# Reordering of the cross-attention pipeline: row-max chunks, value products, the max transpose and value copies

A Trainium2 kernel in raw Bass, reviewed for correctness before it was run.

## The reference

~~~python
import numpy as np
import jax
import jax.numpy as jnp
def _softmax(x, axis=-1):
    return jax.nn.softmax(x, axis=axis)
def _gelu(x):
    return jax.nn.gelu(x, approximate=True)
def _silu(x):
    return jax.nn.silu(x)
def _sigmoid(x):
    return jax.nn.sigmoid(x)
def _layernorm(x, axis=-1, eps=1e-05):
    m = jnp.mean(x, axis=axis, keepdims=True)
    v = jnp.var(x, axis=axis, keepdims=True)
    return (x - m) / jnp.sqrt(v + eps)
def _scatter_add(tgt, idx, src, axis=0):
    return tgt.at[idx].add(src)
def _segment_sum(src, seg, n):
    return jax.ops.segment_sum(src, seg, n)
kernel_name = 'mk_decoder_postln_d1_seqx_r8_0e14db'
def setup_inputs(seed: int=0):
    np.random.seed(seed)
    _w = jnp.asarray
    def _rec_inputs():
        import jax
        import jax.numpy as jnp
        _rk = jax.random.key(seed)
        x = 7.22e-05 + 1 * jax.random.normal(jax.random.fold_in(_rk, 1), (32, 56, 128), jnp.float32)
        _lenS = 56 - jax.random.randint(jax.random.fold_in(_rk, 7), (32,), 0, max(1, 56 // 4) + 1, jnp.int32)
        _lenS2 = 1500 - jax.random.randint(jax.random.fold_in(_rk, 8), (32,), 0, max(1, 1500 // 4) + 1, jnp.int32)
        _ctx_1024P = jax.random.normal(jax.random.fold_in(_rk, 11), (32, 16, 128), jnp.float32)
        _ctx_1024c = jax.random.dirichlet(jax.random.fold_in(_rk, 511), 0.3 * jnp.ones((16,), jnp.float32), (32, 1500))
        _ctx_1024t = jnp.einsum('bsk,bkd->bsd', _ctx_1024c, _ctx_1024P)
        _ctx_1024t = _ctx_1024t * jax.lax.rsqrt(jnp.mean(jnp.square(_ctx_1024t)) + 1e-12) * 0.953939
        ctx_1024 = 4.13588e-05 + 0.999923 * (_ctx_1024t + 0.3 * jax.random.normal(jax.random.fold_in(_rk, 611), (32, 1500, 128), jnp.float32))
        return (x, ctx_1024)
    x, ctx_1024 = _rec_inputs()
    def _L0_attn_setup():
        import jax, jax.numpy as jnp
        import numpy as np
        B, T, C = (8, 256, 128)
        key = jax.random.key(seed)
        ks = jax.random.split(key, 5)
        s_in = 1.0 / np.sqrt(C)
        s3 = 1.0 / np.sqrt(3 * C)
        return {'x': jax.random.normal(ks[0], (B, T, C), dtype=jnp.float32), 'w_attn': jax.random.normal(ks[1], (C, 3 * C), dtype=jnp.float32) * s_in, 'b_attn': jnp.zeros((3 * C,), dtype=jnp.float32), 'w_proj': jax.random.normal(ks[2], (C, C), dtype=jnp.float32) * s_in, 'b_proj': jnp.zeros((C,), dtype=jnp.float32)}
    _L0_attn_all = _L0_attn_setup()
    _L0_attn_in = {k: v for k, v in _L0_attn_all.items() if k in ('w_attn', 'b_attn', 'w_proj', 'b_proj')}
    del _L0_attn_all
    def _L0_xattn_setup():
        import math
        import jax, jax.numpy as jnp
        import numpy as np
        NUM_BUCKETS = 32
        MAX_DISTANCE = 128
        NUM_HEADS = 16
        def _relative_position_bucket_bidirectional(relative_position):
            nb = NUM_BUCKETS // 2
            buckets = (relative_position > 0).astype(jnp.int32) * nb
            rp = jnp.abs(relative_position)
            max_exact = nb // 2
            is_small = rp < max_exact
            rp_safe = jnp.maximum(rp, 1)
            large = max_exact + (jnp.log(rp_safe.astype(jnp.float32) / max_exact) / math.log(MAX_DISTANCE / max_exact) * (nb - max_exact)).astype(jnp.int32)
            large = jnp.minimum(large, nb - 1)
            return buckets + jnp.where(is_small, rp, large)
        def compute_bias(rel_bias, tgt_len, src_len):
            ctx = jnp.arange(tgt_len)[:, None]
            mem = jnp.arange(src_len)[None, :]
            buckets = _relative_position_bucket_bidirectional(mem - ctx)
            values = rel_bias[buckets]
            return jnp.transpose(values, (2, 0, 1))[None]
        key = jax.random.key(seed)
        ks = jax.random.split(key, 7)
        B, S, D = (4, 256, 128)
        s = 1.0 / math.sqrt(D)
        return {'query_states': jax.random.normal(ks[0], (B, S, D), jnp.float32), 'key_value_states': jax.random.normal(ks[1], (B, S, D), jnp.float32), 'wq': jax.random.normal(ks[2], (D, D), jnp.float32) * s, 'wk': jax.random.normal(ks[3], (D, D), jnp.float32) * s, 'wv': jax.random.normal(ks[4], (D, D), jnp.float32) * s, 'wo': jax.random.normal(ks[5], (D, D), jnp.float32) * s, 'rel_bias': jax.random.normal(ks[6], (NUM_BUCKETS, NUM_HEADS), jnp.float32)}
    _L0_xattn_all = _L0_xattn_setup()
    _L0_xattn_in = {k: v for k, v in _L0_xattn_all.items() if k in ('wq', 'wk', 'wv', 'wo', 'rel_bias')}
    del _L0_xattn_all
    def _L0_ffn_setup():
        import jax, jax.numpy as jnp
        import numpy as np
        D_IN, D_HID = (128, 512)
        def _ternary(key, shape):
            return jax.random.randint(key, shape, -1, 2).astype(jnp.float32)
        def _tlin(x, w, s):
            return jnp.einsum('bsi,oi->bso', x, w) * s
        key = jax.random.key(seed)
        ks = jax.random.split(key, 12)
        inv = lambda fan: 1.0 / np.sqrt(fan).astype(np.float32)
        return {'x': jax.random.normal(ks[0], (4, 256, D_IN), dtype=jnp.float32), 'w1_w': _ternary(ks[1], (D_HID, D_IN)), 'w1_s': jax.random.uniform(ks[2], (D_HID,), dtype=jnp.float32) * inv(D_IN), 'w2_w': _ternary(ks[3], (D_HID, D_IN)), 'w2_s': jax.random.uniform(ks[4], (D_HID,), dtype=jnp.float32) * inv(D_IN), 'h1_w': _ternary(ks[5], (D_HID, D_HID)), 'h1_s': jax.random.uniform(ks[6], (D_HID,), dtype=jnp.float32) * inv(D_HID), 'h2_w': _ternary(ks[7], (D_HID, D_HID)), 'h2_s': jax.random.uniform(ks[8], (D_HID,), dtype=jnp.float32) * inv(D_HID), 'w3_w': _ternary(ks[9], (D_IN, D_HID)), 'w3_s': jax.random.uniform(ks[10], (D_IN,), dtype=jnp.float32) * inv(D_HID)}
    _L0_ffn_all = _L0_ffn_setup()
    _L0_ffn_in = {k: v for k, v in _L0_ffn_all.items() if k in ('w1_w', 'w1_s', 'w2_w', 'w2_s', 'h1_w', 'h1_s', 'h2_w', 'h2_s', 'w3_w', 'w3_s')}
    del _L0_ffn_all
    return {'x': x, 'ctx_1024': ctx_1024, 'L0_attn_w_attn': _L0_attn_in['w_attn'], 'L0_attn_b_attn': _L0_attn_in['b_attn'], 'L0_attn_w_proj': _L0_attn_in['w_proj'], 'L0_attn_b_proj': _L0_attn_in['b_proj'], 'L0_xattn_wq': _L0_xattn_in['wq'], 'L0_xattn_wk': _L0_xattn_in['wk'], 'L0_xattn_wv': _L0_xattn_in['wv'], 'L0_xattn_wo': _L0_xattn_in['wo'], 'L0_xattn_rel_bias': _L0_xattn_in['rel_bias'], 'L0_ffn_w1_w': _L0_ffn_in['w1_w'], 'L0_ffn_w1_s': _L0_ffn_in['w1_s'], 'L0_ffn_w2_w': _L0_ffn_in['w2_w'], 'L0_ffn_w2_s': _L0_ffn_in['w2_s'], 'L0_ffn_h1_w': _L0_ffn_in['h1_w'], 'L0_ffn_h1_s': _L0_ffn_in['h1_s'], 'L0_ffn_h2_w': _L0_ffn_in['h2_w'], 'L0_ffn_h2_s': _L0_ffn_in['h2_s'], 'L0_ffn_w3_w': _L0_ffn_in['w3_w'], 'L0_ffn_w3_s': _L0_ffn_in['w3_s']}
def reference(x, ctx_1024, L0_attn_w_attn, L0_attn_b_attn, L0_attn_w_proj, L0_attn_b_proj, L0_xattn_wq, L0_xattn_wk, L0_xattn_wv, L0_xattn_wo, L0_xattn_rel_bias, L0_ffn_w1_w, L0_ffn_w1_s, L0_ffn_w2_w, L0_ffn_w2_s, L0_ffn_h1_w, L0_ffn_h1_s, L0_ffn_h2_w, L0_ffn_h2_s, L0_ffn_w3_w, L0_ffn_w3_s):
    import jax
    import jax.numpy as jnp
    def _L0_attn_ref(x, w_attn, b_attn, w_proj, b_proj):
        import jax, jax.numpy as jnp
        import numpy as np
        B, T, C = (8, 256, 128)
        Bv, Tv, Cv = x.shape
        qkv = x @ w_attn + b_attn
        q, k, v = jnp.split(qkv, 3, axis=-1)
        mask = jnp.where(jnp.tril(jnp.ones((Tv, Tv), dtype=jnp.bool_)), 0.0, -10000000000.0)
        attn = jnp.einsum('btc,bsc->bts', q, k) / jnp.sqrt(jnp.float32(Cv)) + mask
        attn = jax.nn.softmax(attn, axis=-1)
        out = jnp.einsum('bts,bsc->btc', attn, v)
        return out @ w_proj + b_proj
    def _L0_xattn_ref(query_states, key_value_states, wq, wk, wv, wo, rel_bias):
        import math
        import jax, jax.numpy as jnp
        import numpy as np
        NUM_BUCKETS = 32
        MAX_DISTANCE = 128
        NUM_HEADS = 16
        def _relative_position_bucket_bidirectional(relative_position):
            nb = NUM_BUCKETS // 2
            buckets = (relative_position > 0).astype(jnp.int32) * nb
            rp = jnp.abs(relative_position)
            max_exact = nb // 2
            is_small = rp < max_exact
            rp_safe = jnp.maximum(rp, 1)
            large = max_exact + (jnp.log(rp_safe.astype(jnp.float32) / max_exact) / math.log(MAX_DISTANCE / max_exact) * (nb - max_exact)).astype(jnp.int32)
            large = jnp.minimum(large, nb - 1)
            return buckets + jnp.where(is_small, rp, large)
        def compute_bias(rel_bias, tgt_len, src_len):
            ctx = jnp.arange(tgt_len)[:, None]
            mem = jnp.arange(src_len)[None, :]
            buckets = _relative_position_bucket_bidirectional(mem - ctx)
            values = rel_bias[buckets]
            return jnp.transpose(values, (2, 0, 1))[None]
        B, T, D = query_states.shape
        S = key_value_states.shape[1]
        H = NUM_HEADS
        dh = D // H
        def shape(x, L):
            return jnp.transpose(x.reshape(B, L, H, dh), (0, 2, 1, 3))
        q = shape(query_states @ wq, T)
        k = shape(key_value_states @ wk, S)
        v = shape(key_value_states @ wv, S)
        bias = compute_bias(rel_bias, T, S)
        scores = jnp.einsum('bhtd,bhsd->bhts', q, k) + bias
        weights = jax.nn.softmax(scores, axis=-1)
        attn = jnp.einsum('bhts,bhsd->bhtd', weights, v)
        attn = jnp.transpose(attn, (0, 2, 1, 3)).reshape(B, T, D)
        return attn @ wo
    def _L0_ffn_ref(x, w1_w, w1_s, w2_w, w2_s, h1_w, h1_s, h2_w, h2_s, w3_w, w3_s):
        import jax, jax.numpy as jnp
        import numpy as np
        D_IN, D_HID = (128, 512)
        def _ternary(key, shape):
            return jax.random.randint(key, shape, -1, 2).astype(jnp.float32)
        def _tlin(x, w, s):
            return jnp.einsum('bsi,oi->bso', x, w) * s
        h = jax.nn.silu(_tlin(x, w1_w, w1_s)) * _tlin(x, w2_w, w2_s)
        h = jax.nn.gelu(_tlin(h, h1_w, h1_s), approximate=False)
        h = jax.nn.gelu(_tlin(h, h2_w, h2_s), approximate=False)
        return _tlin(h, w3_w, w3_s)
    x = _layernorm(x + _L0_attn_ref(x, L0_attn_w_attn, L0_attn_b_attn, L0_attn_w_proj, L0_attn_b_proj), axis=-1)
    x = _layernorm(x + _L0_xattn_ref(x, ctx_1024, L0_xattn_wq, L0_xattn_wk, L0_xattn_wv, L0_xattn_wo, L0_xattn_rel_bias), axis=-1)
    x = _layernorm(x + _L0_ffn_ref(x, L0_ffn_w1_w, L0_ffn_w1_s, L0_ffn_w2_w, L0_ffn_w2_s, L0_ffn_h1_w, L0_ffn_h1_s, L0_ffn_h2_w, L0_ffn_h2_s, L0_ffn_w3_w, L0_ffn_w3_s), axis=-1)
    return x
_drawn_inputs = setup_inputs
def setup_inputs(seed=0):
    import zlib
    import numpy as np
    out = dict(_drawn_inputs(seed))
    spreads = {'L0_attn_b_attn': (0.0, 0.1), 'L0_attn_b_proj': (0.0, 0.1)}
    factors = {'L0_ffn_w1_w': 8.0,
     'L0_ffn_w1_s': 8.0,
     'L0_ffn_w2_w': 8.0,
     'L0_ffn_w2_s': 8.0,
     'L0_ffn_h1_w': 8.0,
     'L0_ffn_h1_s': 8.0,
     'L0_ffn_h2_w': 8.0,
     'L0_ffn_h2_s': 8.0,
     'L0_ffn_w3_w': 8.0,
     'L0_ffn_w3_s': 8.0}
    for name, (base, spread) in spreads.items():
        noise = np.random.default_rng([zlib.crc32(name.encode()), seed]).standard_normal(out[name].shape)
        drawn = base * np.exp(spread * noise) if base else spread * noise
        out[name] = jnp.asarray(drawn.astype(out[name].dtype))
    for name, factor in factors.items():
        out[name] = (out[name] * factor).astype(out[name].dtype)
    return out
~~~

## The kernel before

This version passed the check below.

Parts that the change does not touch are left out, as marked.

~~~python
from contextlib import ExitStack
import numpy as np
import concourse.bass as bass
from concourse import mybir
F32 = mybir.dt.float32
BF16 = mybir.dt.bfloat16
ALU = mybir.AluOpType
ACT = mybir.ActivationFunctionType
AX = mybir.AxisListType
B, T, C, S = 32, 56, 128, 1500
H, DH = 16, 8
HID = 512
P = 128
EPS = 1e-5
TOK = B * T
GB = 8
NG = B // GB
GT = GB * T
TT = 2 * T
NTG = GT // TT
PAIRS = H // 2
SLOTS = 6
KPART = (0, 1, 2, 0, 1, 0)
QPART = (0, 0, 0, 1, 1, 2)
STEP = SLOTS + 1
LANES = 2 * DH
M_ROW = STEP * LANES - 1
AUG = M_ROW + 3
HT = H * T
HALF = HT // 2
ST = -(-S // P)
CH = 500
NCH = S // CH
BOUND = (0, S - 2 * 512, S - 512, S)
FIRST_CH = BOUND[1]
RING = 3
SA_K = 2
SPARE = 2
Q_LOAD = 16 * SLOTS
BODY = 6
HEAD_START = 8
NEAR = 146
URANGE = NEAR + T - 1
VG = 6
A_COLS, B_COLS = 3 * T, 2 * T
PIECES = 5
E_RING = 4
ST_BANKS, MAX_BANKS = 3, 3
MASKED = -10000000000.0
LOWEST = -3.0e38
TWO_ONES = float(np.array([0x3F803F80], np.uint32).view(np.float32)[0])
def st_rows(j):
    return min(P, S - j * P)
class Shared:
    pass
def stack_rows(slot, first=0, lanes=LANES):
    return slice(STEP * first + slot, STEP * (first + lanes - 1) + slot + 1, STEP)
def stack_k(sp, d, m, u, signal, part=None):
    r = u % RING
    for slot, i in enumerate(KPART):
        if part is not None and i != part:
            continue
        sp.dma_start(m.kst[stack_rows(slot), r, :, :],
# ... lines 64 to 76 left out
def max_scores(nc, m, dst, r, c, p):
    lo, hi = BOUND[c], BOUND[c + 1]
    return nc.tensor.matmul(dst[0:TT, 0:hi - lo], m.qst[0:M_ROW, r, p, :], m.kst[0:M_ROW, r, p, lo:hi],
                            start=True, stop=True)
def reduce_scores(nc, m, src, r, c, p):
    if c == 0:
        return nc.vector.tensor_tensor_reduce(
            out=m.near_out[:, p % MAX_BANKS, :], in0=src[0:TT, 0:FIRST_CH], in1=m.near_nat[:, p, :],
            scale=1.0, scalar=LOWEST, op0=ALU.add, op1=ALU.max, accum_out=m.cmax[:, r, 0, p:p + 1])
    return nc.vector.tensor_reduce(m.cmax[:, r, c, p:p + 1], src[0:TT, 0:BOUND[c + 1] - BOUND[c]], AX.X, ALU.max)
def self_attention_block(nc, d, m):
    with ExitStack() as ctx:
        sem = lambda n: ctx.enter_context(nc.semaphore("sa_" + n))
        sb = lambda n, sh, dt=F32: ctx.enter_context(nc.sbuf_tensor(n, sh, dt))
# ... lines 91 to 110 left out
        ps = ctx.enter_context(nc.psum_tensor("sa_ps", [P, 8, 512], F32))
# ... lines 112 to 122 left out
        K_AT, K_BANK = {1: 0, 5: 1}, (6, 2)
        NEAR_AT = {7: 0, 8: 1}
# ... lines 125 to 131 left out
        NIN, NLD = 16 * 4, 16 * 5
# ... lines 133 to 205 left out
        def _(pe):
            pe.wait_ge(s_ur, 32)
            nc.tensor.matmul(ps[0:H, 5, 0:URANGE], rel[:, :], onehot[:, :], start=True, stop=True).then_inc(s_u, 1)
            for g, st in schedule((5, 1, 3, 4, 0, 2, 6)):
                if st == "start" and g in K_AT:
                    n = K_AT[g]
                    pe.wait_ge(s_wk, 16)
# ... lines 213 to 215 left out
                    for c in range(NCH):
                        if n and c == 0:
                            pe.wait_ge(s_kf, 3 * n)
                        if c == 2:
# ... lines 220 to 224 left out
                if (g, st) == (1, "start"):
                    pe.wait_ge(s_ld, NLD)
                if st == "start" and g in NEAR_AT:
                    i = NEAR_AT[g]
                    pe.wait_ge(s_un, 32)
# ... lines 230 to 261 left out
                if st == 2:
                    pe.wait_ge(s_p, g + 1)
                    if g:
                        pe.wait_ge(s_pte, g)
                    else:
                        pe.wait_ge(s_ue, 1)
                    for b in range(GB):
                        mm = nc.tensor.transpose(ps[0:T, 5, b * T:(b + 1) * T], sc[:, g, b, :], m.ident[0:T, 0:T])
                    mm.then_inc(s_pt, 1)
                if st == 3:
                    pe.wait_ge(s_pte, g + 1)
                    pe.wait_ge(s_ve, g + 1)
                    if g:
                        pe.wait_ge(s_oe, g)
                    else:
                        pe.wait_ge(s_kf, 3)
                    for b in range(GB):
# ... lines 279 to 303 left out
        def _(act):
# ... lines 305 to 308 left out
            for g, st in schedule((5, 3, 1, "pt", 4, 0, 6)):
                if st == "start" and g in NEAR_AT:
                    i = NEAR_AT[g]
                    cols = slice(i * 4 * TT, (i + 1) * 4 * TT)
                    act.wait_ge(s_nt, i + 1)
                    nc.scalar.copy(m.near_t0[:, cols], ps[:, 2, 0:4 * TT]).then_inc(s_nte, 1)
                    nc.scalar.copy(m.near_t1[:, cols], ps[0:NEAR - P, 3, 0:4 * TT]).then_inc(s_nte, 1)
                if st == "start" and g in K_AT:
                    n = K_AT[g]
                    if n:
# ... lines 319 to 412 left out
                    ins.then_inc(s_x1, 1)
                if st == 6:
                    q = lambda i: qpart[:, i, g * GT:(g + 1) * GT]
                    dve.wait_ge(s_q1, g + 1)
                    nc.vector.tensor_tensor(qrest[:, g, :], ps[:, 0, 0:GT], q(0), ALU.subtract).then_inc(s_qr, 1)
                    dve.wait_ge(s_qr, g + 1)
                    link(nc.vector.tensor_copy(q(1), qrest[:, g, :]))
                    nc.vector.tensor_tensor(q(2), qrest[:, g, :], q(1), ALU.subtract).then_inc(s_q3, 1)
def cross_attention_block(nc, d, m):
    with ExitStack() as ctx:
        sem = lambda n: ctx.enter_context(nc.semaphore("ca_" + n))
        sb = lambda n, sh, dt=F32: ctx.enter_context(nc.sbuf_tensor(n, sh, dt))
        wk, wv, sel, ctxt = m.wk, m.wv, m.sel, m.ctxt
        k_left, kpart = sb("k_left", [C, S]), sb("kpart", [C, 3, S], BF16)
        e_sb = sb("e_sb", [P, E_RING, HT])
        nm3, nmp, ident_b = sb("nm3", [TT, 3, PAIRS], BF16), sb("nmp", [3 * PAIRS, TT], BF16), sb("ident_b", [TT, TT], BF16)
        x_sb, den, rec = sb("x_sb", [P, PIECES * T]), sb("den", [P, PIECES * T]), sb("rec", [P, PIECES * T])
        own, x_own = sb("own", [P, PIECES]), sb("x_own", [P, PIECES * T])
        max_ps = ctx.enter_context(nc.psum_tensor("max_ps", [P, MAX_BANKS, 512], F32))
        st_ps = ctx.enter_context(nc.psum_tensor("st_ps", [P, ST_BANKS, 512], F32))
        pv_ps = ctx.enter_context(nc.psum_tensor("pv_ps", [P, 512], F32))
        misc = ctx.enter_context(nc.psum_tensor("misc", [P, 512], F32))
        nm_ps = pv_ps[:, 512 - 2 * PAIRS:512].rearrange("q (i p) -> q i p", i=2)
        s_own = sem("own")
        s_ctx = m.s_ctx
        s_kw, s_q = [sem(f"kw{i}") for i in range(3)], [sem(f"q{r}") for r in range(RING)]
        s_md = [sem(f"md{r}") for r in range(2)]
        s_mx, s_mr = m.s_mx, m.s_mr
        s_st, s_kp, s_vp, s_nt, s_pv, s_dn = (sem(n) for n in ("st", "kp", "vp", "nt", "pv", "dn"))
        s_kf, s_ve, s_ex, s_xr, s_nr, s_dr = (sem(n) for n in ("kf", "ve", "ex", "xr", "nr", "dr"))
        s_kr, s_k3, s_ro, s_n0, s_n1, s_n2, s_ib = (sem(n) for n in ("kr", "k3", "ro", "n0", "n1", "n2", "ib"))
        s_nb, s_nm, s_rc, s_xo, s_xh, s_kz = (sem(n) for n in ("nb", "nm", "rc", "xo", "xh", "kz"))
        block = ctx.enter_context(nc.Block())
        def batch(g, u):
            return BODY * g + u
        def run(iteration):
            def whole(eng):
                for b in range(FIRST, B + 1):
                    iteration(0, b)
            return whole
        def filled(g, n, ring, step):
            return BODY // ring * step * g + step * (n // ring + 1)
        def later(g, n):
            return SA_K <= n < B
        def wait(eng, s, v):
            if not isinstance(v, int) or v > 0:
                eng.wait_ge(s, v)
        def live(g, n):
            return not isinstance(g, int) or 0 <= n < B
        FIRST = -2
        M0 = ST - HEAD_START // 2
        CHUNKS = PAIRS * NCH
        PAIRED = ST // 2
        NMT = M0 + 1
        MISC = {10: ("v", 0, 2), 0: ("v", 1, 1), 1: ("v", 2, 1), 3: ("den", 0, -1),
                4: ("k", 0, 3), 5: ("k", 1, 3), 7: ("k", 2, 3), NMT: ("nmt", 0, 1)}
        LATE_K = (5, 7)
        NM, REC_A, REC_B, XH = M0 - 1, 4, 5, 7
        def max_items(g, u, j):
            for i in range(2):
                lag, n = (1, 2 * (j + ST - M0) + i) if j < M0 else (2, 2 * (j - M0) + i)
                if live(g, u + lag):
                    yield lag, n, n // PAIRS, n % PAIRS
        def misc_user(g, u, j):
            user = MISC.get(j)
            return user if user and (later if user[0] == "k" else live)(g, u + user[2]) else None
        def misc_free(pe, g, u, j):
            for back in range(1, 4 * ST):
                uu, jj = u + (j - back) // ST, (j - back) % ST
                user = misc_user(g, uu, jj)
                if user:
                    kind, part, lag = user
                    n = batch(g, uu + lag)
                    if kind == "k":
                        pe.wait_ge(s_kf, 3 * (n - SA_K) + part + 1)
                    elif kind == "v":
                        pe.wait_ge(s_ve, 3 * n + part + 1)
                    else:
                        pe.wait_ge(s_dr if kind == "den" else s_nr, n + 1)
                    return
        @block.tensor
        def _(pe):
            def scores(g, u, j):
                if j == 0:
                    pe.wait_ge(s_md[u % 2], filled(g, u, 2, 16))
                K = st_rows(j)
                for h in range(2):
                    w = 2 * (batch(g, u) * ST + j) + h
                    wait(pe, s_ex, w - ST_BANKS + 1)
                    for p in range(4):
                        mm = nc.tensor.matmul(st_ps[0:K, w % ST_BANKS, p * TT:(p + 1) * TT],
                                              m.kst[0:AUG, u % RING, 4 * h + p, j * P:j * P + K],
                                              m.qst[0:AUG, u % RING, 4 * h + p, :],
                                              start=True, stop=True)
                    mm.then_inc(s_st, 1)
            def max_chunk(g, u, item):
                lag, n, c, p = item
                r = (u + lag) % RING
                if n == 0:
                    if later(g, u + lag):
                        pe.wait_ge(s_q[r], filled(g, u + lag - SA_K, RING, Q_LOAD))
                    else:
                        pe.wait_ge(m.s_ql[r], Q_LOAD)
                    pe.wait_ge(m.s_kl[r], filled(g, u + lag, RING, 96))
                wait(pe, s_mr, batch(g, u + lag) * CHUNKS + n - MAX_BANKS + 1)
                max_scores(nc, m, max_ps[:, n % MAX_BANKS, :], r, c, p).then_inc(s_mx, 1)
            def value_pair(g, u, t):
                n = batch(g, u)
                wait(pe, s_ex, 2 * (n * ST + t + 2))
                if t == 0:
                    wait(pe, s_xr, n)
                    wait(pe, s_ve, 3 * n + 3)
                for j in (t, t + 1):
                    K = st_rows(j)
                    for q in range(4):
                        nc.tensor.matmul(pv_ps[32 * q:32 * q + 32, 0:A_COLS],
                                         m.vals[0:K, u % 2, j, 32 * q:32 * q + 32],
                                         e_sb[0:K, j % E_RING, q * A_COLS:(q + 1) * A_COLS],
                                         start=(j == 0), stop=(j == ST - 1), skip_group_check=True)
                for j in (t, t + 1):
                    K = st_rows(j)
                    for i in range(2):
                        q = i + 2 * (j % 2)
                        off = 4 * A_COLS + i * B_COLS
                        mm = nc.tensor.matmul(pv_ps[32 * q:32 * q + 32, A_COLS:A_COLS + B_COLS],
                                              m.vals[0:K, u % 2, j, 32 * (4 + i):32 * (5 + i)],
                                              e_sb[0:K, j % E_RING, off:off + B_COLS],
                                              start=False, stop=(j >= ST - 2), skip_group_check=True)
                mm.then_inc(s_pv, 1)
            def iteration(g, u):
                for j in range(ST):
                    if live(g, u):
                        scores(g, u, j)
                    chunks = list(max_items(g, u, j))
                    if chunks:
                        max_chunk(g, u, chunks[0])
                    user = misc_user(g, u, j)
                    if user and user[0] == "nmt":
                        n = batch(g, u + user[2])
                        misc_free(pe, g, u, j)
                        pe.wait_ge(s_ib, 1)
                        pe.wait_ge(s_nm, n + 1)
                        nc.tensor.matmul(misc[0:3 * PAIRS, 0:TT], nm3[:, :, :].rearrange("q i p -> q (i p)"),
                                         ident_b[:, :], start=True, stop=True).then_inc(s_nt, 1)
                    pv = (g, u - 1, ST - 2) if j == 1 else (g, u, j - 3)
                    if j % 2 and live(g, pv[1]):
                        value_pair(*pv)
                    if chunks:
                        max_chunk(g, u, chunks[1])
                    if not user or user[0] == "nmt":
                        continue
                    kind, part, lag = user
                    if u < 0:
                        pe.wait_ge(m.s_w, 16 * 3)
                    misc_free(pe, g, u, j)
                    n, r = batch(g, u + lag), (u + lag) % RING
                    if kind in ("k", "v") and part == 0:
                        pe.wait_ge(s_ctx[r], filled(g, u + lag, RING, 16))
                    if kind == "k":
                        nc.tensor.matmul(misc[:, 0:CH], wk[:, :], ctxt[:, r, part * CH:(part + 1) * CH],
                                         start=True, stop=True).then_inc(s_kp, 1)
                    if kind == "v":
                        for i in range(4):
                            t = 4 * part + i
                            mm = nc.tensor.matmul(misc[0:st_rows(t), i * C:(i + 1) * C],
                                                  ctxt[:, r, t * P:t * P + st_rows(t)], wv[:, :],
                                                  start=True, stop=True)
                        mm.then_inc(s_vp, 1)
                    if kind == "den":
                        pe.wait_ge(s_xr, n + 1)
                        nc.tensor.matmul(misc[:, 0:A_COLS], sel[:, 0, :], x_sb[:, 0:A_COLS], start=True, stop=True)
                        nc.tensor.matmul(misc[:, A_COLS:A_COLS + B_COLS], sel[:, 1, :],
                                         x_sb[:, A_COLS:A_COLS + B_COLS], start=True, stop=True).then_inc(s_dn, 1)
            run(iteration)(pe)
        @block.vector
        def _(dve):
            def iteration(g, u):
                b = batch(g, u)
                for j in range(ST):
                    if j < 2 and live(g, u):
                        for h in range(2):
                            w = 2 * (b * ST + j) + h
                            dve.wait_ge(s_st, w + 1)
                            if j == 0:
                                t, near = st_ps[:, w % ST_BANKS, 0:HALF], m.near_t0[:, h * HALF:(h + 1) * HALF]
                            else:
                                t = st_ps[0:NEAR - P, w % ST_BANKS, 0:HALF].rearrange("p (h t) -> p h t", t=T)
                                t = t[:, :, T - NEAR + P:T]
                                near = m.near_t1[:, h * HALF:(h + 1) * HALF].rearrange("p (h t) -> p h t", t=T)
                                near = near[:, :, T - NEAR + P:T]
                            nc.vector.tensor_tensor(t, t, near, ALU.add).then_inc(s_nb, 1)
                    if j == XH and live(g, u - 1):
                        dve.wait_ge(s_ro, b)
                        dve.wait_ge(s_rc, 2 * b)
                        nc.vector.tensor_tensor(rec[:, :], x_own[:, :], rec[:, :], ALU.mult).then_inc(s_xo, 1)
                    for lag, n, c, p in max_items(g, u, j):
                        dve.wait_ge(s_mx, (b + lag) * CHUNKS + n + 1)
                        reduce_scores(nc, m, max_ps[:, n % MAX_BANKS, :], (u + lag) % 2, c, p).then_inc(s_mr, 1)
                    if j == NM and live(g, u + 1):
                        dve.wait_ge(s_mr, (b + 2) * CHUNKS)
                        wait(dve, s_nt, b + 1)
                        wait(dve, s_nm, b + 1)
                        nc.vector.tensor_reduce(nm_ps[0:TT, 0, :], m.cmax[:, (u + 1) % 2, :, :].rearrange("q c p -> q p c"),
                                                AX.X, ALU.max, negate=True).then_inc(s_n0, 1)
                        dve.wait_ge(s_n0, b + 2)
                        nc.vector.tensor_copy(nm3[:, 0, :], nm_ps[0:TT, 0, :]).then_inc(s_n1, 1)
                        dve.wait_ge(s_n1, 2 * b + 3)
                        nc.vector.tensor_tensor(nm_ps[0:TT, 1, :], nm_ps[0:TT, 0, :], nm3[:, 0, :], ALU.subtract).then_inc(s_n1, 1)
                        dve.wait_ge(s_n1, 2 * b + 4)
                        nc.vector.tensor_copy(nm3[:, 1, :], nm_ps[0:TT, 1, :]).then_inc(s_n2, 1)
                        dve.wait_ge(s_n2, b + 2)
                        nc.vector.tensor_tensor(nm3[:, 2, :], nm_ps[0:TT, 1, :], nm3[:, 1, :], ALU.subtract).then_inc(s_nm, 1)
                    if live(g, u - 1):
                        if j == REC_A:
                            dve.wait_ge(s_dr, b)
                            wait(dve, s_xh, 2 * (b - 1))
                            nc.vector.reciprocal(rec[:, 0:A_COLS], den[:, 0:A_COLS]).then_inc(s_rc, 1)
                        if j == REC_B:
                            nc.vector.reciprocal(rec[:, A_COLS:A_COLS + B_COLS],
                                                 den[:, A_COLS:A_COLS + B_COLS]).then_inc(s_rc, 1)
                        if j == XH:
                            dve.wait_ge(s_xo, b)
                            for i, (lo, hi) in enumerate(((0, A_COLS), (A_COLS, A_COLS + B_COLS))):
                                nc.vector.tensor_reduce(m.xh[:, i, bass.ds((b - 1) * T, T)],
                                                        rec[:, lo:hi].rearrange("p (i t) -> p t i", t=T),
                                                        AX.X, ALU.add).then_inc(s_xh, 1)
            run(iteration)(dve)
        @block.scalar
        def _(act):
            def v_copy(n, u, c):
                act.wait_ge(s_vp, 3 * n + c + 1)
                src = misc[:, :].rearrange("p (i n) -> p i n", i=4)
                dst = m.vals[:, u % 2, 4 * c:4 * c + 4, :]
                parts = ((P, 0, 4),) if c < 2 else ((P, 0, 3), (st_rows(ST - 1), 3, 4))
                for K, a, z in parts:
                    nc.scalar.copy(dst[0:K, a:z, 0:128].rearrange("p i (g n) -> p i g n", g=4)[:, :, :, 0:24],
                                   src[0:K, a:z, 0:96].rearrange("p i (g n) -> p i g n", g=4))
                    ins = nc.scalar.copy(
                        dst[0:K, a:z, 128:192].rearrange("p i (g n) -> p i g n", g=2)[:, :, :, 0:16],
                        src[0:K, a:z, 96:128].rearrange("p i (g n) -> p i g n", g=2))
                ins.then_inc(s_ve, 1)
            def first_of_k(g, u, j):
                kind, part, lag = misc_user(g, u, j)
                n = batch(g, u + lag)
                act.wait_ge(s_kp, 3 * (n - SA_K) + part + 1)
                if n > SA_K:
                    act.wait_ge(s_k3, 3 * (n - SA_K - 1) + part + 1)
                if part == 0:
                    wait(act, s_kw[0], 16 * (n - SA_K))
                nc.scalar.copy(kpart[:, 0, part * CH:(part + 1) * CH], misc[:, 0:CH])
            def rest_of_k(g, u, j):
                user = misc_user(g, u, j)
                if user and user[0] == "k":
                    if j in LATE_K:
                        first_of_k(g, u, j)
                    cols = slice(user[1] * CH, (user[1] + 1) * CH)
                    nc.scalar.copy(k_left[:, cols], misc[:, 0:CH]).then_inc(s_kf, 1)
            def iteration(g, u):
                b = batch(g, u)
                for j in range(ST):
                    if j == NMT and live(g, u + 1):
                        act.wait_ge(s_nt, b + 2)
                        if live(g, u):
                            act.wait_ge(s_md[u % 2], filled(g, u, 2, 16))
                        nc.scalar.copy(nmp[:, :], misc[0:3 * PAIRS, 0:TT]).then_inc(s_nr, 1)
                    if live(g, u):
                        K = st_rows(j)
                        wait(act, s_pv, b * PAIRED + j // 2 - 1)
                        for h in range(2):
                            w = 2 * (b * ST + j) + h
                            if j < 2:
                                act.wait_ge(s_nb, 4 * b + 2 * j + h + 1)
                            act.wait_ge(s_st, w + 1)
                            nc.scalar.activation(e_sb[0:K, j % E_RING, h * HALF:(h + 1) * HALF],
                                                 st_ps[0:K, w % ST_BANKS, 0:HALF], ACT.Exp).then_inc(s_ex, 1)
                            if h == 0:
                                rest_of_k(g, u, j - 1)
                    else:
                        rest_of_k(g, u, j - 1)
                    if j == 1 and live(g, u - 1):
                        act.wait_ge(s_pv, b * PAIRED)
                        wait(act, s_ro, b - 1)
                        nc.scalar.copy(x_sb[:, :], pv_ps[:, 0:PIECES * T]).then_inc(s_xr, 1)
                    user = misc_user(g, u, j)
                    if user:
                        kind, part, lag = user
                        n = batch(g, u + lag)
                        if kind == "k" and j not in LATE_K:
                            first_of_k(g, u, j)
                        if kind == "v":
                            v_copy(n, u + lag, part)
                        if kind == "den":
                            act.wait_ge(s_dn, n + 1)
                            wait(act, s_rc, 2 * n)
                            nc.scalar.copy(den[:, :], misc[:, 0:PIECES * T]).then_inc(s_dr, 1)
            run(iteration)(act)
        @block.gpsimd
        def _(pool):
            nc.gpsimd.tensor_copy(ident_b[:, :], m.ident[0:TT, 0:TT]).then_inc(s_ib, 1)
            pool.wait_ge(s_own, 16)
            def split_k(g, u, c):
                b = batch(g, u)
                if not later(g, u + 3):
                    return
                cols, i = slice(c * CH, (c + 1) * CH), b + 3 - SA_K
                pool.wait_ge(s_kf, 3 * i + c + 1)
                if c == 0:
                    wait(pool, s_kw[1], 16 * i)
                    wait(pool, s_kw[2], 16 * i)
                nc.gpsimd.tensor_tensor(kpart[:, 1, cols], k_left[:, cols], kpart[:, 0, cols],
                                        ALU.subtract).then_inc(s_kr, 1)
                pool.wait_ge(s_kr, 6 * i + 2 * c + 1)
                nc.gpsimd.tensor_tensor(k_left[:, cols], k_left[:, cols], kpart[:, 0, cols],
                                        ALU.subtract).then_inc(s_kr, 1)
                pool.wait_ge(s_kr, 6 * i + 2 * c + 2)
                nc.gpsimd.tensor_tensor(kpart[:, 2, cols], k_left[:, cols], kpart[:, 1, cols],
                                        ALU.subtract).then_inc(s_k3, 1)
            def iteration(g, u):
                b = batch(g, u)
                if live(g, u - 1):
                    pool.wait_ge(s_xr, b)
                    wait(pool, s_xo, b - 1)
                    nc.gpsimd.tensor_tensor(x_own[:, :].rearrange("p (i t) -> p i t", t=T),
                                            x_sb[:, :].rearrange("p (i t) -> p i t", t=T),
                                            own[:, :].unsqueeze(2).broadcast_to([P, PIECES, T]),
                                            ALU.mult).then_inc(s_ro, 1)
                split_k(g, u, 0)
                split_k(g, u, 1)
                split_k(g, u, 2)
            run(iteration)(pool)
        @block.sync
        def _(sp):
            def load_ctx(n, u):
                sp.dma_start(ctxt[:, u % RING, :], d["ctxT"][bass.ds(n * C, C), :]).then_inc(s_ctx[u % RING], 16)
            def store_k(u, i):
                sp.dma_start(m.kparts[u % RING, i, :, :], kpart[:, i, :]).then_inc(s_kw[i], 16)
            def iteration(g, u):
                b = batch(g, u)
                if later(g, u + 2):
                    wait(sp, s_st, 2 * b * ST)
                    if u + 2 == SPARE:
                        sp.wait_ge(s_kz, 32)
                    stack_q(sp, d, m, b + 2, u + 2, s_q[(u + 2) % RING], (0,))
                    for part in range(3):
                        sp.wait_ge(s_kw[part], 16 * (u + 3 - SA_K))
                        stack_k(sp, d, m, u + 2, m.s_kl[(u + 2) % RING], part)
                    stack_q(sp, d, m, b + 2, u + 2, s_q[(u + 2) % RING], range(1, SLOTS))
                if live(g, u + 4) and u > FIRST:
                    if live(g, u + 1):
                        sp.wait_ge(s_vp, 3 * (b + 2))
                    load_ctx(b + 4, u + 4)
                if later(g, u + 3):
                    sp.wait_ge(s_kf, 3 * (u + 4 - SA_K))
                    store_k(u + 3, 0)
                if live(g, u + 1):
                    sp.wait_ge(s_nr, b + 2)
                    sp.dma_start(m.qst[M_ROW:AUG, (u + 1) % RING, :, :],
# ... lines 770 to 786 left out
def ffn_block(nc, d, m):
    KC = HID // P
    with ExitStack() as ctx:
        sem = lambda n: ctx.enter_context(nc.semaphore("ff_" + n))
        sb = lambda n, sh, dt=F32: ctx.enter_context(nc.sbuf_tensor(n, sh, dt))
# ... lines 792 to 800 left out
        ps = ctx.enter_context(nc.psum_tensor("ff_ps", [P, 8, 512], F32))
# ... lines 802 to 805 left out
        NLD = 16 * 10
        BANKS = 6
        items = [("in", g, o, w) for g in range(NG) for o in range(KC) for w in range(2)]
        items += [("h1", g, o, 0) for g in range(NG) for o in range(KC)]
        items += [("h2", g, o, 0) for g in range(NG) for o in range(KC)]
        number = {it: n for n, it in enumerate(items)}
        def bank(n):
            return 2 + n % BANKS
        Y_BANK = (0, 7, 6, 5)
        def free(pe, n):
            if n < BANKS and bank(n) in Y_BANK:
                pe.wait_ge(s_ye, Y_BANK.index(bank(n)) + 1)
            if n >= BANKS:
                kind, g, o, w = items[n - BANKS]
                s = {("in", 0): s_g, ("in", 1): s_u, ("h1", 0): s_h1, ("h2", 0): s_h2}[kind, w]
                pe.wait_ge(s, g * KC + o + 1)
        @block.sync
# ... lines 823 to 839 left out
        def _(pe):
# ... lines 841 to 854 left out
            def product(n):
                kind, g, o, w = items[n]
                free(pe, n)
                if kind == "in":
                    pe.wait_ge(s_te, g + 1)
                    mm = nc.tensor.matmul(ps[:, bank(n), 0:GT], (w1, w2)[w][:, o * P:(o + 1) * P], x2t[:, g, :],
                                          start=True, stop=True)
                else:
                    weights, src, s = (h1, ha, s_u) if kind == "h1" else (h2, hb, s_h1)
                    pe.wait_ge(s, (g + 1) * KC)
                    for k in range(KC):
# ... lines 866 to 873 left out
            for g in range(NG):
                for n in range(2 * KC * g, 2 * KC * (g + 1)):
                    product(n)
                    if n == 2 * KC * g + KC and g + 1 < NG:
                        transposes(g + 1)
            def output(g):
# ... lines 880 to 896 left out
        def _(act):
# ... lines 898 to 908 left out
            for g in range(NG):
                for o in range(KC):
# ... lines 911 to 914 left out
                    nc.scalar.activation(gate[:, o % 2, :], ps[:, bank(n), 0:GT], ACT.Silu,
                                         scale=scales[:, 0, o:o + 1]).then_inc(s_g, 1)
                    if o == KC // 2 and g + 1 < NG:
                        transposed(g + 1)
                if g + 2 < NG:
                    deviation(g + 2)
            for kind, row, dst, s in (("h1", 2, hb, s_h1), ("h2", 3, ha, s_h2)):
                for g in range(NG):
                    for o in range(KC):
                        n = number[kind, g, o, 0]
                        act.wait_ge(s_mm, n + 1)
                        nc.scalar.activation(dst[:, o, g, :], ps[:, bank(n), 0:GT], ACT.Gelu,
                                             scale=scales[:, row, o:o + 1]).then_inc(s, 1)
                    if kind == "h2" and g:
                        deviation(g - 1, NG)
            deviation(NG - 1, NG)
# ... lines 931 to 980 left out
def build(nc, d):
    with ExitStack() as ctx:
        sb = lambda n, sh, dt=F32: ctx.enter_context(nc.sbuf_tensor(n, sh, dt))
# ... lines 984 to 988 left out
        m.s_qd = [ctx.enter_context(nc.semaphore(f"qd{g}")) for g in range(NG)]
        m.s_ql = [ctx.enter_context(nc.semaphore(f"ql{n}")) for n in range(SA_K)]
        m.s_kl = [ctx.enter_context(nc.semaphore(f"kl{r}")) for r in range(RING)]
        m.s_ctx = [ctx.enter_context(nc.semaphore(f"ctx{r}")) for r in range(RING)]
        m.s_w = ctx.enter_context(nc.semaphore("w"))
        m.s_mx, m.s_mr = ctx.enter_context(nc.semaphore("mx")), ctx.enter_context(nc.semaphore("mr"))
        m.s_wo = ctx.enter_context(nc.semaphore("wo_ready"))
# ... lines 996 to 999 left out
        with ExitStack() as inner:
            ib = lambda n, sh, dt=F32: inner.enter_context(nc.sbuf_tensor(n, sh, dt))
# ... lines 1002 to 1006 left out
            m.near_out, m.cmax = ib("near_out", [TT, MAX_BANKS, FIRST_CH], BF16), ib("cmax", [TT, 2, NCH, PAIRS])
            m.vals = ib("vals", [P, 2, ST, 32 * VG])
            self_attention_block(nc, d, m)
            cross_attention_block(nc, d, m)
        ffn_block(nc, d, m)
def _bucket_start():
    return [1, 2, 3, 4, 5, 6, 7, 8, 12, 16, 23, 32, 46, 64, 91]
def _onehot():
    starts = _bucket_start()
    out = np.zeros((32, URANGE), np.float32)
    for u in range(URANGE):
        r = u - (T - 1)
        out[(16 if r > 0 else 0) + sum(abs(r) >= x for x in starts), u] += 1.0
        out[31, u] -= 1.0
    return out
def _selectors():
    out = np.zeros((2, P, P), np.float32)
    for q in range(4):
        out[0, 32 * q + 31, 32 * q:32 * q + 32] = 1.0
        for r in (q % 2, q % 2 + 2):
            out[1, 32 * r + 31, 32 * q:32 * q + 32] = 1.0
    return out
def _by_pair(w):
    return np.asarray(w).reshape(C, PAIRS, 2, DH).transpose(0, 2, 3, 1).reshape(C, C)
def _wo_rows(wo):
    out = np.zeros((P, 2, C), wo.dtype)
    rows = wo.reshape(H, DH, C)
    for q in range(4):
        for k in range(3):
            out[32 * q + 8 * k:32 * q + 8 * k + 8, 0] = rows[3 * q + k]
        for k in range(2):
            out[32 * q + 8 * k:32 * q + 8 * k + 8, 1] = rows[12 + 2 * (q % 2) + k]
    return out
def _own():
    out = np.zeros((P, PIECES), np.float32)
    for row in range(P):
        for i in range(PIECES):
            out[row, i] = row % 32 // 8 == (i if i < 3 else i - 3)
    return out
def kernel(x, ctx_1024, L0_attn_w_attn, L0_attn_b_attn, L0_attn_w_proj, L0_attn_b_proj, L0_xattn_wq, L0_xattn_wk,
           L0_xattn_wv, L0_xattn_wo, L0_xattn_rel_bias, L0_ffn_w1_w, L0_ffn_w1_s, L0_ffn_w2_w, L0_ffn_w2_s,
# ... lines 1048 to 1069 left out
    for name, a in arrays.items():
        a = np.ascontiguousarray(a)
        ins[f"in_{name}"] = a
        d[name] = nc.dram_tensor(f"in_{name}", a.shape, mybir.dt.from_np(a.dtype), kind="ExternalInput").ap()
    d["out"] = nc.dram_tensor("out", (TOK, C), F32, kind="ExternalOutput").ap()
    d["skew"] = nc.dram_tensor("skew", (H, T, URANGE), F32, kind="Internal").ap()
    d["qslots"] = nc.dram_tensor("qslots", (2, SLOTS, C // 2, TOK), BF16, kind="Internal").ap()
    d["kparts"] = nc.dram_tensor("kparts", (RING, 2, 3, C // 2, S), BF16, kind="Internal").ap()
    build(nc, d)
    r = _run(nc, [ins], core_ids=[0])
    return np.asarray(r.results[0]["out"]).reshape(B, T, C)
~~~

## The change

The change smooths the tensor and scalar engines' work in the cross-attention loop. The last row-max chunk of an iteration moves to step 0 of the next one through a new `max_order`, which PE and DVE both walk. The value product of a step is issued before the transpose of the negated maxima, so PE has work while DVE finishes splitting them. The third value copy joins the late copies and runs after the first exponential half of the following step.

~~~diff
--- before.py
+++ after.py
@@ -465,15 +465,22 @@
         PAIRED = ST // 2
         NMT = M0 + 1
         MISC = {10: ("v", 0, 2), 0: ("v", 1, 1), 1: ("v", 2, 1), 3: ("den", 0, -1),
                 4: ("k", 0, 3), 5: ("k", 1, 3), 7: ("k", 2, 3), NMT: ("nmt", 0, 1)}
-        LATE_K = (5, 7)
+        LATE = (1, 5, 7)
         NM, REC_A, REC_B, XH = M0 - 1, 4, 5, 7
         def max_items(g, u, j):
             for i in range(2):
                 lag, n = (1, 2 * (j + ST - M0) + i) if j < M0 else (2, 2 * (j - M0) + i)
                 if live(g, u + lag):
                     yield lag, n, n // PAIRS, n % PAIRS
+        def max_order(g, u, j):
+            items = list(max_items(g, u, j))
+            if j == ST - 1:
+                return items[:1]
+            if j == 0:
+                return [(lag - 1, n, c, p) for lag, n, c, p in list(max_items(g, u - 1, ST - 1))[1:]] + items
+            return items
         def misc_user(g, u, j):
             user = MISC.get(j)
             return user if user and (later if user[0] == "k" else live)(g, u + user[2]) else None
         def misc_free(pe, g, u, j):
@@ -542,24 +549,24 @@
             def iteration(g, u):
                 for j in range(ST):
                     if live(g, u):
                         scores(g, u, j)
-                    chunks = list(max_items(g, u, j))
+                    chunks = max_order(g, u, j)
                     if chunks:
                         max_chunk(g, u, chunks[0])
+                    pv = (g, u - 1, ST - 2) if j == 1 else (g, u, j - 3)
+                    if j % 2 and live(g, pv[1]):
+                        value_pair(*pv)
                     user = misc_user(g, u, j)
                     if user and user[0] == "nmt":
                         n = batch(g, u + user[2])
                         misc_free(pe, g, u, j)
                         pe.wait_ge(s_ib, 1)
                         pe.wait_ge(s_nm, n + 1)
                         nc.tensor.matmul(misc[0:3 * PAIRS, 0:TT], nm3[:, :, :].rearrange("q i p -> q (i p)"),
                                          ident_b[:, :], start=True, stop=True).then_inc(s_nt, 1)
-                    pv = (g, u - 1, ST - 2) if j == 1 else (g, u, j - 3)
-                    if j % 2 and live(g, pv[1]):
-                        value_pair(*pv)
-                    if chunks:
-                        max_chunk(g, u, chunks[1])
+                    for item in chunks[1:]:
+                        max_chunk(g, u, item)
                     if not user or user[0] == "nmt":
                         continue
                     kind, part, lag = user
                     if u < 0:
@@ -604,9 +611,9 @@
                     if j == XH and live(g, u - 1):
                         dve.wait_ge(s_ro, b)
                         dve.wait_ge(s_rc, 2 * b)
                         nc.vector.tensor_tensor(rec[:, :], x_own[:, :], rec[:, :], ALU.mult).then_inc(s_xo, 1)
-                    for lag, n, c, p in max_items(g, u, j):
+                    for lag, n, c, p in max_order(g, u, j):
                         dve.wait_ge(s_mx, (b + lag) * CHUNKS + n + 1)
                         reduce_scores(nc, m, max_ps[:, n % MAX_BANKS, :], (u + lag) % 2, c, p).then_inc(s_mr, 1)
                     if j == NM and live(g, u + 1):
                         dve.wait_ge(s_mr, (b + 2) * CHUNKS)
@@ -659,12 +666,14 @@
                     act.wait_ge(s_k3, 3 * (n - SA_K - 1) + part + 1)
                 if part == 0:
                     wait(act, s_kw[0], 16 * (n - SA_K))
                 nc.scalar.copy(kpart[:, 0, part * CH:(part + 1) * CH], misc[:, 0:CH])
-            def rest_of_k(g, u, j):
+            def late_copies(g, u, j):
                 user = misc_user(g, u, j)
+                if user and user[0] == "v" and j in LATE:
+                    v_copy(batch(g, u + user[2]), u + user[2], user[1])
                 if user and user[0] == "k":
-                    if j in LATE_K:
+                    if j in LATE:
                         first_of_k(g, u, j)
                     cols = slice(user[1] * CH, (user[1] + 1) * CH)
                     nc.scalar.copy(k_left[:, cols], misc[:, 0:CH]).then_inc(s_kf, 1)
             def iteration(g, u):
@@ -685,22 +694,22 @@
                             act.wait_ge(s_st, w + 1)
                             nc.scalar.activation(e_sb[0:K, j % E_RING, h * HALF:(h + 1) * HALF],
                                                  st_ps[0:K, w % ST_BANKS, 0:HALF], ACT.Exp).then_inc(s_ex, 1)
                             if h == 0:
-                                rest_of_k(g, u, j - 1)
+                                late_copies(g, u, j - 1)
                     else:
-                        rest_of_k(g, u, j - 1)
+                        late_copies(g, u, j - 1)
                     if j == 1 and live(g, u - 1):
                         act.wait_ge(s_pv, b * PAIRED)
                         wait(act, s_ro, b - 1)
                         nc.scalar.copy(x_sb[:, :], pv_ps[:, 0:PIECES * T]).then_inc(s_xr, 1)
                     user = misc_user(g, u, j)
                     if user:
                         kind, part, lag = user
                         n = batch(g, u + lag)
-                        if kind == "k" and j not in LATE_K:
+                        if kind == "k" and j not in LATE:
                             first_of_k(g, u, j)
-                        if kind == "v":
+                        if kind == "v" and j not in LATE:
                             v_copy(n, u + lag, part)
                         if kind == "den":
                             act.wait_ge(s_dn, n + 1)
                             wait(act, s_rc, 2 * n)
~~~

## The check

The check is the build for the chip, then a run in the instruction-level simulator with its race detector on. The run must end, and the outputs must be finite and agree with the reference within bounds. The ways it can end:

A. it passes
B. a data race: two accesses to the same memory (SBUF, PSUM or DRAM) that nothing orders, a PSUM bank conflict among them
C. a semaphore race: a wait that different increments can meet, or an increment or clear that is not ordered with a wait and can change what the wait sees
D. deadlock or hang: instructions wait on each other for ever, whether the build finds the cycle, the simulator stops, or the run times out
E. NaN or inf turns up in an output or on the way
F. wrong values: finite, but they differ from the reference by more than the check allows
G. a read of memory that was never written or still holds another tile's data, or an access out of bounds
H. the build refuses the kernel: no space, an operand or instruction that the hardware rules do not allow, or a check of the builder such as low-precision accumulation
I. the chip stops the program with an error

## The review, before the run

Constants: ST = 12, M0 = 8, NMT = 9, NM = 7, CHUNKS = 24, MAX_BANKS = 3.

**Deferred max chunk.** `max_items` gives n = 8+2j, 9+2j with lag 1 for j < 8, and n = 0..7 with lag 2 for j = 8..11.
- `max_order` leaves n = 6 at j = 11 and puts n = 7 with lag 1 before 8 and 9 at the next j = 0. It is the same batch, so ring slot `(u + lag) % RING` and cmax parity are unchanged.
- At u = -2, j = 0 nothing is live. At u = -1 batch 0 gets its n = 7. At u = 30 batch 31 gets its n = 7, and at u = 31 the list is empty. No chunk is lost or doubled.
- PE and DVE both see 0..23 in order, so the `s_mx` and `s_mr` counts hold. Chunk n still waits for `n - MAX_BANKS + 1`, and 24 is a multiple of 3, so `max_ps` reuse is safe.
- At j = 0, chunk 9 needs items 0..6 reduced, and DVE did those at j = 11 or earlier. The near adds precede the reduces, so the exponentials are not blocked. No cycle.

**Late value copy.** Only j = 1 (part 2, lag 1) moves.
- ACT copies it at j = 2 after the h = 0 exponential. The else branch covers u = -1.
- PE's next user of `misc` is `den` at j = 3, or k at j = 4. `misc_free` still looks back to v part 2 and waits for `s_ve` 3n+3.
- The scores PE issues before the wait at j = 3 need only exponentials that ACT runs before the copy, and the copy itself waits only for `s_vp`, which PE raises at j = 1. No deadlock.
- `vals[(u+1)%2]` rows 8..11 share a slot with batch u-1. `value_pair(u-1, 10)` precedes the v matmul on PE, and ACT waits for `s_vp`. Safe.

**Value product ahead of the transpose.** This deserves the least trust. `nm_ps = pv_ps[:, 512 - 2 * PAIRS:512]` puts DVE's scratch for the maxima in columns 496..511 of the bank where `value_pair` accumulates columns 0..279. The bytes are disjoint, but bank and quadrants are the same: DVE uses partitions 0..111 and the products cover all four quadrants. The Trainium skill's PSUM page says engines must be kept apart per bank and quadrant, whatever the addresses.

The old order:
- *Before NM:* at j = 7 PE issues `value_pair(u, 4)`, then chunk 23. DVE waits for chunk 23 and for `s_mr >= (b + 2) * CHUNKS` before touching `nm_ps`.
- *After NM:* at j = 9 PE ran `pe.wait_ge(s_nm, n + 1)` and the transpose, and only then `value_pair(u, 6)`. That wait was what held the product back until DVE's last read of `nm_ps`.

The new code issues `value_pair(u, 6)` before that wait. Other waits that might take its place:
- `scores(9)` waits for `s_ex`. Exponentials up to j = 8 depend on `s_st`, `s_nb` and `s_pv`, none of them downstream of NM.
- Chunk n = 2 at j = 9 waits for `s_mr >= 24(u+2)`. Reduce 23 satisfies that, just before NM starts.
- `value_pair(u, 6)` waits for `s_ex >= 2 * (12u + 8)`, and skips the `s_xr` and `s_ve` waits because t = 6.
- ACT's wait for `s_nt` at j = 9 comes after all of these.

So nothing orders PE's writes into `pv_ps` against NM's reduce, copies and subtracts on `nm_ps`. NM is five dependent DVE instructions that start at the event releasing chunk 2; PE has one chunk matmul before the products. Overlap is likely as well as possible. The first exposed iteration is u = 0: at u = -1 NM runs but no value product is live. At j = 11 the product follows the `s_nm` wait, so only the j = 9 product is exposed.

**Rest.** Shapes, dtypes, allocations, DMA waits and numerics are untouched. Values would probably stay right in a model that only tracks bytes, so the expected report is a PE/DVE conflict on the `pv_ps` bank.

Chances: A 7%, B 87%, C 1%, D 2%, E 0.5%, F 1%, G 0.5%, H 0.5%, I 0.5%.

Forecast: B

## The result

The version failed with a data race.

~~~text
PsumBankConflict: PSUM bank conflict (core 0): PE WRITE(pv_ps) and the earlier DVE READ(pv_ps) both use PSUM bank 6, partitions 0-31, and nothing orders them: the earlier instruction is DVE instruction #178 and engine PE is only synchronized with DVE instructions through #174. Two engines may not access one 2048-byte PSUM bank within the same 32-partition quadrant at the same time, reads included and whether or not their bytes overlap (here partitions 0-111 on DVE and 0-31 on PE): the bank is one single-ported RAM per partition and the hardware does not arbitrate. On trn2 the NEFF runs to completion and NRT reports TRAINIUM_NC_ERROR_TYPE_PSUM_COLLISION (NRT_EXEC_COMPLETED_WITH_ERR, code 1004), a colliding read can return corrupted data and a colliding Activation or DVE write is mostly dropped; measured for every pairing of a PE write, an Activation read or write and a DVE read or write in one block, clean across quadrants and across banks. Order the two with a semaphore wait, or put them on different banks. (neuron-cc's scheduler fences such pairs, in a pass concourse does not run; Tile serializes the accesses to each PSUM bank.)
Prior Instruction I-9853 : DVE TensorCopy wait:S[ca_n1]>=4 out=[dt.bfloat16@nm3_set+8:[[24, 112], [1, 8]]] in=[dt.float32@pv_ps_set+504:[[512, 112], [1, 8]]]  update:S[ca_n2]++1
Current Instruction I-1019 :  PE Matmult wait:S[ca_ex]>=16 out=[dt.float32@pv_ps_set:[[512, 32], [1, 168]]] in=[dt.float32@e_sb_set+1792:[[3584, 128], [1, 168]], dt.float32@vals_set+1152:[[4608, 128], [1, 32]]] start_tensor_calc=False stop_tensor_calc=False tile_size=(128, 32) tile_position=(0, 0) 
~~~

## The repair

A later version passed the same check. Against the failing version:

~~~diff
--- before.py
+++ after.py
@@ -547,27 +547,28 @@
                                               start=False, stop=(j >= ST - 2), skip_group_check=True)
                 mm.then_inc(s_pv, 1)
             def iteration(g, u):
                 for j in range(ST):
                     if live(g, u):
                         scores(g, u, j)
                     chunks = max_order(g, u, j)
                     if chunks:
                         max_chunk(g, u, chunks[0])
+                    if j == NMT and live(g, u + 1):
+                        pe.wait_ge(s_nm, batch(g, u + 1) + 1)
                     pv = (g, u - 1, ST - 2) if j == 1 else (g, u, j - 3)
                     if j % 2 and live(g, pv[1]):
                         value_pair(*pv)
                     user = misc_user(g, u, j)
                     if user and user[0] == "nmt":
                         n = batch(g, u + user[2])
                         misc_free(pe, g, u, j)
                         pe.wait_ge(s_ib, 1)
-                        pe.wait_ge(s_nm, n + 1)
                         nc.tensor.matmul(misc[0:3 * PAIRS, 0:TT], nm3[:, :, :].rearrange("q i p -> q (i p)"),
                                          ident_b[:, :], start=True, stop=True).then_inc(s_nt, 1)
                     for item in chunks[1:]:
                         max_chunk(g, u, item)
                     if not user or user[0] == "nmt":
                         continue
                     kind, part, lag = user
                     if u < 0:
                         pe.wait_ge(m.s_w, 16 * 3)
~~~

## Which parts matter

Each of these was run through the same check:

- only the part of the repair at lines 556 to 556 (from `pv = (g, u - 1, ST - 2) if j == 1 else (g, u, j - 3)`) of the failing version: passed the check
- only the part of the repair at lines 564 to 564 (from `pe.wait_ge(s_nm, n + 1)`) of the failing version: failed with a data race ("RaceCondition: Single-core race (core 0) / READ(nm3) without proper synchronization with prior op WRITE(nm3) which is DVE instruction #135, but this READ is only synchronized with DVE instructions through #133. / Prior Instruction I-9749 : DVE TensorCopy wait:S[ca_n0]>=1 out=[dt.bfloat16@nm3_set:[[24, 112], [1, 8]]] in=[dt.float32@pv_ps_set+496:[[512, 112], [1, 8]]]  update:S[ca_n1]++1")

## Why

**The fault.** The scratch for the negated maxima lives in the bank where the value products accumulate: `nm_ps = pv_ps[:, 512 - 2 * PAIRS:512]`. With PAIRS = 8 that is columns 496 to 511. `value_pair` writes columns 0 to 279 of the same bank. The bytes are disjoint, but the bank and the quadrants are shared, because DVE uses 112 partitions and the products cover all four quadrants.

At j = NMT = 9, PE used to issue chunk 2, `pe.wait_ge(s_nm, n + 1)`, the transpose, and then `value_pair(u, 6)`. That wait guarded `nm3` for the transpose. It also kept the product off the bank until DVE's last read of `nm_ps`. The change puts the product ahead of the wait.

**Reading the message.**
- The PE instruction waits for `ca_ex` >= 16. In `value_pair`, `2 * (n * ST + t + 2)` is 16 for n = 0, t = 6. The `vals` offset of 1152 is 6 × 192, which is slice j = 6 of buffer 0. This is `value_pair(0, 6)` at u = 0, j = 9.
- The DVE instruction waits for `ca_n1` >= 4, which is `2 * b + 4` with b = 0. It reads `pv_ps` at 504, which is 496 + 8. This is `nc.vector.tensor_copy(nm3[:, 1, :], nm_ps[0:TT, 1, :])` at u = 0, the fourth of the five instructions of the NM step.
- If the fourth is #178, the step starts at #175, and #174 is the reduce of chunk 23 just before it. PE's last wait on DVE was for chunk 2 of batch 2: 48 + 2 − 3 + 1 = 48. The 48th `s_mr` increment is that reduce. So PE is known to be past #174 and nothing later.

At u = -1 the NM step also runs, but `live(g, pv[1])` is false there, so no product meets it. The first exposed trip is u = 0.

**The repair.** The insertion before the product is
`if j == NMT and live(g, u + 1): pe.wait_ge(s_nm, batch(g, u + 1) + 1)`.
It has the same condition and value as the old wait. `s_nm` is raised by the last instruction of the NM step, which follows the other four through `s_n0`, `s_n1` and `s_n2`. So every access DVE makes to `nm_ps` in that step is finished before the product writes. Run alone, this part passed. It is a cure, because it supplies the missing order between the two engines.

Deleting the later `pe.wait_ge(s_nm, n + 1)` cures nothing. Alone it failed with a race on `nm3`: the transpose then reads `nm3` without waiting for DVE's writes to it. That message shows `ca_n0` >= 1, so b = -1, one trip before any product is live. With the insertion in place the old wait is redundant, since an equal wait already stands before it on PE.

The deferred max chunk and the late value copy are untouched by the repair and remain in the version that passed, so they are not the cause.

**Not settled.** The runs do not show whether the product overlapped any instruction of the NM step in time, or by how much. Moving `nm_ps` to another bank was not run; `max_ps`, `st_ps`, `pv_ps` and `misc` already fill the eight banks and PE writes all of them, so the scratch would need an order against PE there too.

## On a chip

Yes, if the two accesses fall at the same time. The Trainium skill's PSUM page says the hardware does not arbitrate between engines in one bank and quadrant: the run ends with status 1004, colliding reads mostly return wrong data, and a colliding VectorE write is mostly dropped, so the maxima in `nm3` could be corrupted. No chip run is shown, so how often the two would overlap is not known.

## The review in hindsight

The review was right in letter, place and trip. The deciding step was to treat `nm_ps` as sharing a bank with `value_pair` despite disjoint columns, and then to ask what `pe.wait_ge(s_nm, n + 1)` had protected besides `nm3`.

It then tried each other wait on the path. It found that `s_mr >= 24(u+2)` is met "just before NM starts", which is what the tool reports as synchronization only through #174. It also predicted u = 0 as the first exposed iteration, because no product is live at u = -1, and the semaphore values in the message confirm that.

Its clearances of the deferred chunk and the late value copy are borne out by the repaired version, which keeps both and passes. No real flaw stands out. Its remark that values would probably stay right in a model that tracks only bytes was not tested.

## What to carry to other kernels

When an instruction moves ahead of a semaphore wait, list everything the wait ordered, not only the operand of the instruction it stands beside. For PSUM, list accesses by bank and 32-partition quadrant, because a scratch slice in unused columns of an accumulator bank can still conflict with matmuls into the same quadrants of that bank. Then take each remaining wait before the moved instruction and count which producer instruction it reaches. Here the furthest reached the reduce just before the step that mattered.
